# A change to a kernel

A Trainium2 kernel in raw Bass. Each change is traced through the code before it is run; then its result is given, and at the end why.

## The inputs

From the reference program:

~~~python
kernel_name = 'mk_vit_tower_d1_tok_img512_r4_fbbe28'
~~~

The reference program's inputs, by name, type and shape:

~~~text
x: float32 [8, 1, 128, 128]
L0_tok_W1_w: float32 [128, 256]
L0_tok_W1_b: float32 [128]
L0_tok_W1_sw: float32 [128, 256]
L0_tok_W1_sb: float32 [128]
L0_tok_W2_w: float32 [128, 256]
L0_tok_W2_b: float32 [128]
L0_tok_W2_sw: float32 [128, 256]
L0_tok_W2_sb: float32 [128]
L0_tok_W3_w: float32 [128, 128]
L0_tok_W3_b: float32 [128]
L0_tok_eps_in1: float32 [256]
L0_tok_eps_out1: float32 [128]
L0_tok_eps_in2: float32 [256]
L0_tok_eps_out2: float32 [128]
L0_attn_Wqkv: float32 [384, 128]
L0_attn_bqkv: float32 [384]
L0_attn_Wproj: float32 [128, 128]
L0_attn_bproj: float32 [128]
L0_ffn_ln_g: float32 [128]
L0_ffn_ln_b: float32 [128]
L0_ffn_wg_group: float32 [128, 4]
L0_ffn_wg_inner: float32 [4, 128, 8]
L0_ffn_W1: float32 [4, 8, 128, 512]
L0_ffn_b1: float32 [4, 8, 512]
L0_ffn_W2: float32 [4, 8, 512, 128]
L0_ffn_b2: float32 [4, 8, 128]
L0_ffn_gln_g: float32 [4, 128]
L0_ffn_gln_b: float32 [4, 128]
~~~

## The kernel

This version passes the check below. Parts that the changes do not touch are left out, as marked.

~~~python
from contextlib import ExitStack
import numpy as np
import concourse.bass as bass
from concourse import mybir
F32 = mybir.dt.float32
F16 = mybir.dt.float16
ALU = mybir.AluOpType
ACT = mybir.ActivationFunctionType
AX = mybir.AxisListType
P = 128
IMG, PIX, PATCH = 8, 128, 16
SIDE = PIX // PATCH
L = SIDE * SIDE
N = IMG * L
NC = N // P
FEAT = PATCH * PATCH
KF = FEAT // P
D = 128
HEADS = 8
HD = D // HEADS
G, E, H = 4, 8, 512
HC = H // P
SETS = G + 1
EPS = 1e-5
TINY = 2.0 ** -60
WCOLS = HC + 2 * H
WSPLIT = 4
AHEAD = 2
STEPS = E * HC
LAG = 6
OUT_LAG = 2
RING = 8
ACT_HIGH = (0, 2)
BACK_STEP = 9
Y_ROOT_STEP = 18
DVE_HEADS = 5
SEED_STEP = LAG + 2
PT_BANK = [6, 7, 0, 1]
def columns(parts):
    at, where = 0, {}
    for name, width in parts:
        where[name] = slice(at, at + width)
        at += width
# ... lines 44 to 50 stand in the diff
TOK_AT, TOK_W = columns(TOK_PARTS)
MID_AT, MID_W = columns(MID_PARTS)
FFN_AT, FFN_W = columns(FFN_PARTS)
def vit_tower(nc, tok_in, x_in, mid_in, ffn_in, experts, out):
    ctx = ExitStack()
    with ctx:
        def sb(name, shape, dt=F32):
            return ctx.enter_context(nc.sbuf_tensor(name, shape, dt))
        def sem(name):
            return ctx.enter_context(nc.semaphore(name))
        bank = [ctx.enter_context(nc.psum_tensor(f"bank{i}", [P, 512], F32)) for i in range(8)]
# ... lines 62 to 65 left out
        ffn = sb("ffn", [P, FFN_W])
        def tk(name):
            return tok[:, TOK_AT[name]]
        def md(name):
            return mid[:, MID_AT[name]]
        def ff(name):
            return ffn[:, FFN_AT[name]]
# ... lines 73 to 81 left out
        gate_u = sb("gate_u", [P, N])
        gate_n = sb("gate_n", [P, N])
        gate_d = sb("gate_d", [P, N])
        gate_r = sb("gate_r", [P, N])
        gated = sb("gated", [P, N])
        pe_b3 = sb("pe_b3", [P, D])
        h0 = sb("h0", [P, NC, D])
        h0_bproj = sb("h0_bproj", [P, NC, D])
        stats = sb("stats", [P, NC, 6])
        mv = sb("mv", [P, NC, 2])
        small = sb("small", [P, 8, NC])
        xhat = sb("xhat", [P, NC, D])
        xhatT = sb("xhatT", [P, N])
        rot_a = sb("rot_a", [P, 2, N])
        rot_b = sb("rot_b", [P, 2, N])
        qkT = sb("qkT", [P, 2, N])
# ... lines 98 to 109 stand in the diff
        zhat = sb("zhat", [P, NC, D])
        inpT = sb("inpT", [P, N])
        zT = sb("zT", [P, N])
        z_hi = sb("z_hi", [P, N], F16)
        z_lo = sb("z_lo", [P, N], F16)
# ... lines 115 to 122 left out
        gatesT = sb("gatesT", [SETS * E, N])
        out_acc = sb("out_acc", [P, NC, D])
        w_stage = sb("w_stage", [P, E, WCOLS])
        w_hi = sb("w_hi", [P, WSPLIT, 2 * H], F16)
        w_lo = sb("w_lo", [P, WSPLIT, 2 * H], F16)
# ... lines 128 to 142 stand in the diff
        iw_landed = [sem(f"iw_landed{i}") for i in range(E)]
        gates_stored, out_stored = sem("gates_stored"), sem("out_stored")
        dve_chain, act_chain, pool_chain = sem("dve_chain"), sem("act_chain"), sem("pool_chain")
        noise_ready, noise_root = sem("noise_ready"), sem("noise_root")
        weights_noisy = sem("weights_noisy")
        gate_mm, inner_mm = sem("gate_mm"), sem("inner_mm")
        cap_ready, u_ready = sem("cap_ready"), sem("u_ready")
        denom_ready, denom_inverse = sem("denom_ready"), sem("denom_inverse")
        gated_ready, h0_mm, h0_ready = sem("gated_ready"), sem("h0_mm"), sem("h0_ready")
        h0b_ready = sem("h0b_ready")
        var_ready, root_ready = sem("var_ready"), sem("root_ready")
        xhat_ready, xhatT_mm, xhatT_ready = sem("xhat_ready"), sem("xhatT_mm"), sem("xhatT_ready")
        qk_mm, v_mm = sem("qk_mm"), sem("v_mm")
# ... lines 156 to 163 stand in the diff
        inp_ready, inpT_mm, inpT_ready = sem("inp_ready"), sem("inpT_mm"), sem("inpT_ready")
        zhat_ready, zT_mm, zT_ready = sem("zhat_ready"), sem("zT_mm"), sem("zT_ready")
        z_hi_ready, z_lo_ready = sem("z_hi_ready"), sem("z_lo_ready")
        logits_mm, gap_ready, gap_exp = sem("logits_mm"), sem("gap_ready"), sem("gap_exp")
        gates_ready, gatesT_mm, gatesT_ready = sem("gates_ready"), sem("gatesT_mm"), sem("gatesT_ready")
        b2_mm, moe_seeded, seed_out_mm = sem("b2_mm"), sem("moe_seeded"), sem("seed_out_mm")
        w_hi_ready, w_lo_ready = sem("w_hi_ready"), sem("w_lo_ready")
        up_done, relu_done = sem("up_done"), sem("relu_done")
        act_hi_done = sem("act_hi_done")
# ... lines 173 to 179 stand in the diff
        def wide(ap, shape):
            return ap.to_broadcast(shape)
        def reuse(eng, signal, count):
            if not isinstance(count, int) or count > 0:
                eng.wait_ge(signal, count)
        @block.sync
        def _(sync):
# ... lines 187 to 190 left out
            sync.dma_start(ffn[:], ffn_in).then_inc(ffn_landed, 16)
# ... lines 192 to 194 left out
            sync.dma_start(gates_dram[:, :], gatesT[0:G * E, :]).then_inc(gates_stored, 16)
            sync.wait_ge(gates_stored, 16)
            for e in range(E):
                sync.dma_start(iw_rows[:, e, :], gates_dram[e:e + 1, :].to_broadcast([P, N])).then_inc(iw_landed[e], 16)
            with sync.Fori(1, G) as g:
                for e in range(E):
                    expert = sync.snap(g * E + e)
                    through, biased = sync.snap(g * E + (e + 1 - E)), sync.snap(g * STEPS + (HC * (e + 1) - STEPS))
                    sync.wait_ge(relu_done, biased)
                    sync.sem_inc(held, 1)
                    sync.dma_start(w_stage[:, e, :], experts[bass.ds(expert, 1), :, :].squeeze(0)).then_inc(w_landed[e], 16)
                    sync.wait_ge(o_gated_ready, through)
                    sync.sem_inc(held, 1)
                    sync.dma_start(iw_rows[:, e, :], gates_dram[bass.ds(expert, 1), :].to_broadcast([P, N])).then_inc(iw_landed[e], 16)
            for e in range(AHEAD):
# ... lines 210 to 218 stand in the diff
            pe.wait_ge(weights_noisy, 1)
            wn = w_noisy[:].rearrange("p (k w h) -> p k w h", k=KF, w=2)
            for w, done in ((0, gate_mm), (1, inner_mm)):
                for k in range(KF):
                    mm = nc.tensor.matmul(bank[w][:], wn[:, k, w, :], patches[:, k, :], start=(k == 0), stop=(k == KF - 1))
                mm.then_inc(done, 1)
            pe.wait_ge(mid_landed, 16)
            pe.wait_ge(gated_ready, 1)
            for c in range(NC):
                mm = nc.tensor.matmul(bank[2][:, c * P:(c + 1) * P], gated[:, c * P:(c + 1) * P], md("w3T"), start=True, stop=True)
            mm.then_inc(h0_mm, 1)
            for c in range(NC):
                pe.wait_ge(xhat_ready, c + 1)
                mm = nc.tensor.transpose(bank[3][:, c * P:(c + 1) * P], xhat[:, c, :], ident)
            mm.then_inc(xhatT_mm, 1)
            pe.wait_ge(xhatT_ready, 1)
            for i in range(4):
                w = mid[:, MID_AT["wqkvT"].start + i * D:MID_AT["wqkvT"].start + (i + 1) * D]
                nc.tensor.matmul(bank[4 + i][:], w, xhatT[:], start=True, stop=True).then_inc(qk_mm, 1)
# ... lines 238 to 245 stand in the diff
            pe.wait_ge(k_heads_dve, DVE_HEADS)
            pe.wait_ge(k_heads_act, HEADS - DVE_HEADS)
            pe.wait_ge(h0_ready, 1)
            for c in range(NC):
                for half in range(2):
                    b = 2 * c + half
                    mm = nc.tensor.matmul(bank[2 + c][half * L:(half + 1) * L, :], qkT[:, 0, b * L:(b + 1) * L],
                                          k_heads[:, b].rearrange("p h k -> p (h k)"), start=True, stop=True)
                mm.then_inc(scores_mm, 1)
# ... lines 255 to 276 stand in the diff
                mm = nc.tensor.transpose(bank[5][:, c * P:(c + 1) * P], zhat[:, c, :], ident)
            mm.then_inc(zT_mm, 1)
            for c in range(NC):
                pe.wait_ge(inp_ready, c + 1)
                mm = nc.tensor.transpose(bank[4][:, c * P:(c + 1) * P], inp[:, c, :], ident)
            mm.then_inc(inpT_mm, 1)
            pe.wait_ge(ffn_landed, 16)
            pe.wait_ge(inpT_ready, 1)
            for c in range(NC):
                nc.tensor.matmul(bank[6][:, c * G:(c + 1) * G], inpT[:, c * P:(c + 1) * P], ff("wg"), start=True, stop=True)
            pe.wait_ge(zT_ready, 1)
            for c in range(NC):
                mm = nc.tensor.matmul(bank[6][:, 128 + c * G * E:128 + (c + 1) * G * E], zT[:, c * P:(c + 1) * P], ff("wgi"), start=True, stop=True)
            mm.then_inc(logits_mm, 1)
            def up(g, s):
# ... lines 292 to 296 left out
                cols = slice(c * P, (c + 1) * P)
                nc.tensor.matmul(bank[c][:], w_hi[:, e % WSPLIT, cols], z_hi[:], start=True, stop=False)
                nc.tensor.matmul(bank[c][:], w_hi[:, e % WSPLIT, cols], z_lo[:], start=False, stop=False)
                nc.tensor.matmul(bank[c][:], w_lo[:, e % WSPLIT, cols], z_hi[:], start=False, stop=True).then_inc(up_done, 1)
            def down(g, s):
                e, c = divmod(s, HC)
                pe.wait_ge(split_done, g * STEPS + (s + 1))
                if c == 0:
                    reuse(pe, o_gated_ready, g * E + (e - 1))
                cols = slice(H + c * D, H + (c + 1) * D)
                o = bank[4 + e % 2]
                nc.tensor.matmul(o[:], w_hi[:, e % WSPLIT, cols], h_hi[:, e % 2, c, :], start=(c == 0), stop=False)
                nc.tensor.matmul(o[:], w_hi[:, e % WSPLIT, cols], h_lo[:, e % 2, c, :], start=False, stop=False)
                nc.tensor.matmul(o[:], w_lo[:, e % WSPLIT, cols], h_hi[:, e % 2, c, :], start=False, stop=(c == HC - 1)).then_inc(down_done, 1)
# ... lines 311 to 319 stand in the diff
                    mm = nc.tensor.transpose(bank[7][0:SETS * E, c * P:(c + 1) * P], gates[:, c].rearrange("p s e -> p (s e)"), ident)
                mm.then_inc(gatesT_mm, 1)
            def moe_bias(g):
                pe.wait_ge(gatesT_ready, 1)
                if g >= 2:
                    pe.wait_ge(moe_seeded, g - 1)
                b2 = ffn[0:SETS * E, FFN_AT["b2"].start + g * D:FFN_AT["b2"].start + (g + 1) * D]
                nc.tensor.matmul(bank[6 + g % 2][:], b2, gatesT[:], start=True, stop=True).then_inc(b2_mm, 1)
            def out_bias():
                pe.wait_ge(moe_seeded, G)
                for c in range(NC):
                    mm = nc.tensor.matmul(bank[7][:, c * P:(c + 1) * P], gatesT[:, c * P:(c + 1) * P],
                                          ffn[0:SETS * E, FFN_AT["gln_b"]], start=True, stop=True)
                mm.then_inc(seed_out_mm, 1)
            def group(g):
                for s in range(STEPS):
                    if isinstance(g, int):
# ... lines 337 to 346 left out
                        if s == SEED_STEP + 4 * G:
                            out_bias()
                    else:
                        up(g, s)
                        down(g, s - LAG)
                        if s == BACK_STEP:
                            back(g)
            group(0)
            with pe.Fori(1, G) as g:
# ... lines 356 to 362 stand in the diff
            def link(ins):
                chain[0] += 1
                ins.then_inc(act_chain, 1)
                act.wait_ge(act_chain, chain[0])
            def root(src, tmp, dst, ready):
                link(nc.scalar.activation(tmp, src, ACT.Ln))
                nc.scalar.activation(dst, tmp, ACT.Exp, scale=-0.5).then_inc(ready, 1)
            def split_hi(e):
                nc.scalar.activation(w_hi[:, e % WSPLIT, :], w_stage[:, e, HC:], ACT.Copy).then_inc(w_hi_ready, 1)
# ... lines 372 to 375 left out
            nc.scalar.activation(gate_u[:], gate_cap[:], ACT.Exp).then_inc(u_ready, 1)
            act.wait_ge(denom_ready, 1)
            link(nc.scalar.activation(gate_cap[:], gate_d[:], ACT.Ln))
            nc.scalar.activation(gate_r[:], gate_cap[:], ACT.Exp, scale=-1.0).then_inc(denom_inverse, 1)
# ... lines 380 to 382 left out
            act.wait_ge(var_ready, 1)
            root(small[:, 0, :], small[:, 1, :], small[:, 2, :], root_ready)
            act.wait_ge(xhatT_mm, 1)
            nc.scalar.activation(xhatT[:], bank[3][:], ACT.Copy).then_inc(xhatT_ready, 1)
            act.wait_ge(k_ready, 1)
# ... lines 388 to 401 stand in the diff
            for c in range(NC):
                nc.scalar.activation(inp[:, c, :], h1[:, c, :], ACT.Identity, scale=small[:, 6, c:c + 1], bias=small[:, 2, c:c + 1]).then_inc(inp_ready, 1)
            act.wait_ge(inpT_mm, 1)
            nc.scalar.activation(inpT[:], bank[4][:], ACT.Copy).then_inc(inpT_ready, 1)
            act.wait_ge(zT_ready, 1)
            nc.scalar.activation(z_hi[:], zT[:], ACT.Copy).then_inc(z_hi_ready, 1)
            act.wait_ge(gap_ready, 1)
            nc.scalar.activation(top[:, 5, :], top[:, 4, :], ACT.Exp).then_inc(gap_exp, 1)
            def y_root(g):
# ... lines 411 to 413 left out
                nc.scalar.activation(y_small[:, 1, :], y_small[:, 0, :], ACT.Ln).then_inc(y_root_ready, 1)
                act.wait_ge(y_root_ready, 2 * g - 1)
                nc.scalar.activation(y_small[:, 2, :], y_small[:, 1, :], ACT.Exp, scale=-0.5).then_inc(y_root_ready, 1)
            def group(g):
                for s in range(STEPS):
                    e, c = divmod(s, HC)
                    if isinstance(g, int) and s == LAG + 1:
                        act.wait_ge(gatesT_mm, 1)
                        nc.scalar.activation(gatesT[:], bank[7][0:SETS * E, :], ACT.Copy).then_inc(gatesT_ready, 1)
# ... lines 423 to 427 left out
                    act.wait_ge(up_done, g * STEPS + (s + 1))
                    reuse(act, split_done, g * STEPS + (s + 1 - RING))
                    nc.scalar.activation(relu[:, s % RING, :], bank[c][:], ACT.Relu, bias=w_stage[:, e, c:c + 1]).then_inc(relu_done, 1)
                    if c in ACT_HIGH:
                        reuse(act, down_done, g * STEPS + (s + 1 - 2 * HC))
                        act.wait_ge(relu_done, g * STEPS + (s + 1))
                        nc.scalar.activation(h_hi[:, e % 2, c, :], relu[:, s % RING, :], ACT.Copy).then_inc(act_hi_done, 1)
# ... lines 435 to 439 left out
            y_root(G)
        @block.gpsimd
        def _(pool):
            def split_lo(e):
                nc.gpsimd.tensor_tensor(w_lo[:, e % WSPLIT, :], w_stage[:, e, HC:], w_hi[:, e % WSPLIT, :], ALU.subtract).then_inc(w_lo_ready, 1)
            for e in range(AHEAD):
                pool.wait_ge(w_hi_ready, e + 1)
                split_lo(e)
            pool.wait_ge(mid_landed, 16)
            pool.wait_ge(h0_ready, 1)
# ... lines 450 to 460 stand in the diff
            nc.gpsimd.tensor_tensor(out_acc[:], h1[:], inp[:], ALU.add).then_inc(out_seeded, 1)
            def sum_output(g, e):
                if isinstance(g, int):
                    g, e = g + e // E, e % E
                if isinstance(g, int) and g == 0 and e in (0, E - 1):
                    pool.wait_ge(moe_seeded, G if e else 1)
                pool.wait_ge(o_gated_ready, g * E + (e + 1))
                if not (isinstance(g, int) and g == 0 and e == 0):
                    pool.wait_ge(o_summed, g * E + e)
                if isinstance(g, int):
                    acc = moeT[:, g, :]
                else:
                    acc = moeT[:, bass.ds(g + e // E, 1), :].rearrange("p a n -> p (a n)")
                pool.sem_inc(held, 1)
                nc.gpsimd.tensor_tensor(moe_sumT[:] if e % E == E - 1 else acc, acc, o_gated[:, e % 2, :], ALU.add).then_inc(o_summed, 1)
            def group(g):
                for e in range(E):
                    if not isinstance(g, int) or e >= OUT_LAG:
                        sum_output(g, e - OUT_LAG)
                    pool.wait_ge(w_hi_ready, g * E + (e + AHEAD + 1))
                    split_lo((e + AHEAD) % E)
# ... lines 482 to 488 stand in the diff
            chain = [0]
            def link(ins):
                chain[0] += 1
                ins.then_inc(dve_chain, 1)
                dve.wait_ge(dve_chain, chain[0])
            def newton(ve, y, t, out_):
                link(nc.vector.scalar_tensor_tensor(t, y, -0.5, y, ALU.mult, ALU.mult))
                link(nc.vector.tensor_tensor(t, t, ve, ALU.mult))
                link(nc.vector.scalar_tensor_tensor(out_, t, 1.5, y, ALU.add, ALU.mult))
            def token_stats(src):
                for c in range(NC):
                    ins = nc.vector.bn_stats(stats[:, c, :], src[:, c, :])
                link(ins)
                for c in range(NC):
                    ins = nc.vector.bn_aggr(mv[:, c, :], stats[:, c, :])
                link(ins)
                nc.vector.tensor_scalar(small[:, 0, :], mv[:, :, 1], EPS, None, ALU.add).then_inc(var_ready, 1)
            dve.wait_ge(tok_landed, 16)
            link(nc.vector.scalar_tensor_tensor(noise_abs[:], tok[:, 0:NOISE], -1.0, tok[:, 0:NOISE], ALU.mult, ALU.max))
            nc.vector.tensor_scalar(noise_abs[:], noise_abs[:], TINY, None, ALU.max).then_inc(noise_ready, 1)
            dve.wait_ge(noise_root, 1)
            link(nc.vector.tensor_tensor(noise_f[:], tok[:, 0:NOISE], noise_log[:], ALU.mult))
# ... lines 511 to 513 left out
            nc.vector.tensor_tensor(b_noisy[:], tk("sb"), f_out, ALU.mult).then_inc(dve_chain, 1)
# ... lines 515 to 518 left out
            for i in range(KF * 2):
                cols = slice(i * D, (i + 1) * D)
                ins = nc.vector.scalar_tensor_tensor(w_noisy[:, cols], w_noise[:, cols], f_in[:, i:i + 1], tk("w")[:, cols], ALU.mult, ALU.add)
            ins.then_inc(weights_noisy, 1)
# ... lines 523 to 525 left out
            nc.vector.tensor_scalar(gate_cap[:], bank[0][:], b_noisy[:, 0:1], 20.0, ALU.add, ALU.min).then_inc(cap_ready, 1)
            link(nc.vector.tensor_scalar(gate_in[:], bank[0][:], b_noisy[:, 0:1], None, ALU.add))
            dve.wait_ge(u_ready, 1)
            link(nc.vector.scalar_tensor_tensor(gate_n[:], gate_u[:], 2.0, gate_u[:], ALU.add, ALU.mult))
            nc.vector.tensor_scalar(gate_d[:], gate_n[:], 2.0, None, ALU.add).then_inc(denom_ready, 1)
            dve.wait_ge(inner_mm, 1)
            link(nc.vector.scalar_tensor_tensor(gate_in[:], bank[1][:], b_noisy[:, 1:2], gate_in[:], ALU.add, ALU.mult))
            link(nc.vector.tensor_tensor(gate_n[:], gate_n[:], gate_in[:], ALU.mult))
            dve.wait_ge(denom_inverse, 1)
            nc.vector.tensor_tensor(gated[:], gate_n[:], gate_r[:], ALU.mult).then_inc(gated_ready, 1)
            dve.wait_ge(h0_mm, 1)
            nc.vector.tensor_tensor(h0[:], bank[2][:].rearrange("p (c d) -> p c d", c=NC), pe_b3[:].unsqueeze(1).to_broadcast([P, NC, D]), ALU.add).then_inc(h0_ready, 1)
            dve.wait_ge(h0_ready, 1)
            token_stats(h0)
            dve.wait_ge(root_ready, 1)
            newton(small[:, 0, :], small[:, 2, :], small[:, 3, :], small[:, 6, :])
            for c in range(NC):
                nc.vector.tensor_scalar(xhat[:, c, :], h0[:, c, :], mv[:, c, 0:1], small[:, 6, c:c + 1], ALU.subtract, ALU.mult).then_inc(xhat_ready, 1)
            for n, (i, name, table) in enumerate([(0, "q", "cos"), (0, "qs", "sin"), (1, "k", "cos"), (1, "ks", "sin")]):
                src = {"q": 0, "qs": 1, "k": 2, "ks": 3}[name]
                dst = rot_a if table == "cos" else rot_b
                dve.wait_ge(qk_mm, src + 1)
                turned = (nc.vector.scalar_tensor_tensor(dst[:, i, :].rearrange("p (b l) -> p b l", b=IMG), bank[4 + src][:].rearrange("p (b l) -> p b l", b=IMG),
                                                    mid[:, MID_AT["bqkv"].start + src:MID_AT["bqkv"].start + src + 1],
                                                    md(table).unsqueeze(1).to_broadcast([P, IMG, L]), ALU.add, ALU.mult))
# ... lines 551 to 555 left out
                else:
                    link(turned)
                    nc.vector.tensor_tensor(qkT[:, i, :], rot_a[:, i, :], rot_b[:, i, :], ALU.add).then_inc(k_ready, 1)
                    dve.wait_ge(k_ready, 1)
                    for h in range(DVE_HEADS):
                        nc.vector.tensor_scalar(k_heads[:, :, h, :], qkT[:, 1, :].rearrange("p (b l) -> p b l", b=IMG),
                                                mid[:, MID_AT["headmask"].start + h:MID_AT["headmask"].start + h + 1], None, ALU.mult).then_inc(k_heads_dve, 1)
            for i in range(2):
# ... lines 564 to 600 stand in the diff
            flat = lambda t: t[:].rearrange("p c s e -> p (c s) e")
            spread = lambda ap: ap.unsqueeze(2).to_broadcast([P, NC * SETS, E])
            order = ff("order").unsqueeze(1).to_broadcast([P, NC * SETS, E])
            chain[0] += 2
            nc.vector.memset(logits[:, :, G, G:E], -1e30).then_inc(dve_chain, 1)
            dve.wait_ge(logits_mm, 1)
            nc.vector.tensor_copy(logits[:, :, G, 0:G], bank[6][:, 0:NC * G].rearrange("p (c g) -> p c g", c=NC)).then_inc(dve_chain, 1)
            link(nc.vector.tensor_copy(logits[:].rearrange("p c s e -> p c (s e)")[:, :, 0:G * E],
                                       bank[6][:, 128:128 + NC * G * E].rearrange("p (c x) -> p c x", c=NC)))
# ... lines 610 to 616 left out
            nc.vector.tensor_tensor(top[:, 4, :], top[:, 2, :], top[:, 0, :], ALU.subtract).then_inc(gap_ready, 1)
# ... lines 618 to 627 left out
            nc.vector.tensor_tensor(flat(gates), flat(first), flat(second), ALU.add).then_inc(gates_ready, 1)
            def seed(g):
                dve.wait_ge(b2_mm, g + 1)
                nc.vector.tensor_tensor(moeT[:, g, :], bank[6 + g % 2][:], zT[:], ALU.add).then_inc(moe_seeded, 1)
# ... lines 632 to 635 left out
            def high(g, s):
                e, c = divmod(s, HC)
                dve.wait_ge(relu_done, g * STEPS + (s + 1))
                reuse(dve, down_done, g * STEPS + (s + 1 - 2 * HC))
                nc.vector.tensor_copy(h_hi[:, e % 2, c, :], relu[:, s % RING, :]).then_inc(hi_done, 1)
            def low(g, s):
                e, c = divmod(s, HC)
                own = HC - len(ACT_HIGH)
                if c in ACT_HIGH:
                    dve.wait_ge(act_hi_done, g * (E * len(ACT_HIGH)) + (e * len(ACT_HIGH) + sorted(ACT_HIGH).index(c) + 1))
# ... lines 646 to 668 stand in the diff
                    dve.sem_inc(held, 1)
                    for c in range(NC):
                        ins = nc.vector.bn_aggr(y_mv[:, c, :], y_stats[:, c, :])
# ... lines 672 to 699 stand in the diff
                        high(g, s)
                    low(g, s)
                    if isinstance(g, int):
                        if s in SEED_AT:
# ... lines 704 to 706 left out
                    if s % HC == 2 and (s >= 2 * HC or not isinstance(g, int)):
                        gate_output(g, s // HC - 2)
                    if not isinstance(g, int) and s in Y_AT:
                        y_out(g, Y_AT[s])
            group(0)
# ... lines 712 to 718 stand in the diff
def shape_tables():
    pos = np.arange(L, dtype=np.float32)[:, None]
    div = np.exp(np.arange(0, D, 2, dtype=np.float32) * np.float32(-np.log(10000.0) / D)).astype(np.float32)
    ang = (pos * div).astype(np.float32)
    pe = np.stack([np.sin(ang), np.cos(ang)], axis=-1).reshape(L, D).astype(np.float32)
    freqs = (1.0 / np.float32(10000.0) ** (np.arange(0, HD, 2, dtype=np.float32) / HD)).astype(np.float32)
    turn = np.outer(np.arange(L, dtype=np.float32), freqs).astype(np.float32)
    dim = np.arange(D) % HD
    cos = np.cos(turn)[:, dim // 2].T.astype(np.float32)
# ... lines 728 to 730 left out
    parmask = (p[:, None] // L == (np.arange(D)[None, :] // HD) % 2).astype(np.float32)
# ... lines 732 to 734 left out
def kernel(**inputs):
# ... lines 736 to 739 left out
    def rows(v):
        return np.broadcast_to(v.reshape(1, -1), (P, v.size))
    def pack(parts, values):
        return np.ascontiguousarray(np.concatenate([values[n].reshape(P, w) for n, w in parts], axis=1))
# ... lines 744 to 746 left out
    tok = {
        "noise_in": np.stack([a["L0_tok_eps_in1"], a["L0_tok_eps_in2"]]).reshape(2, KF, P).transpose(2, 1, 0),
        "noise_out": np.stack([a["L0_tok_eps_out1"], a["L0_tok_eps_out2"]], axis=1),
        "noise_row": rows(np.stack([a["L0_tok_eps_out1"], a["L0_tok_eps_out2"]])),
        "b": np.stack([a["L0_tok_W1_b"], a["L0_tok_W2_b"]], axis=1),
        "sb": np.stack([a["L0_tok_W1_sb"], a["L0_tok_W2_sb"]], axis=1),
        "w": feat(a["L0_tok_W1_w"], a["L0_tok_W2_w"]),
        "sw": feat(a["L0_tok_W1_sw"], a["L0_tok_W2_sw"]),
    }
    swap = np.arange(D) ^ 1
    wq, wk, wv = a["L0_attn_Wqkv"].reshape(3, D, D)
    bq, bk, bv = a["L0_attn_bqkv"].reshape(3, D)
# ... lines 759 to 765 stand in the diff
    b2 = np.zeros((P, G, D), np.float32)
    for g in range(G):
        b2[g * E:(g + 1) * E, g] = a["L0_ffn_b2"][g]
    gln_b = np.zeros((P, D), np.float32)
    gln_b[G * E:G * E + G] = a["L0_ffn_gln_b"]
    ffn = {
        "wg": a["L0_ffn_wg_group"], "wgi": a["L0_ffn_wg_inner"].transpose(1, 0, 2), "ln_g": a["L0_ffn_ln_g"],
        "ln_b": a["L0_ffn_ln_b"], "order": t["order"], "gln_g": rows(a["L0_ffn_gln_g"]), "gln_b": gln_b, "b2": b2,
# ... lines 774 to 786 left out
~~~

## The check

Each version is built for the chip and then run in the instruction-level simulator with its race detector on. The run must end, and the outputs must be finite and agree with the reference within bounds. A version can fail by a data race, a semaphore race, a deadlock, NaN or inf, wrong values, a read of memory that it has not written, or a refusal by the build. The simulator fills memory that was never written with NaN and refuses most reads of bytes that still belong to an earlier tile.

## Change 1, to the kernel above

~~~diff
--- before.py
+++ after.py
@@ -44,7 +44,7 @@
     return where, at
 TOK_PARTS = [("noise_in", KF * 2), ("noise_out", 2), ("noise_row", 2 * D), ("b", 2), ("sb", 2), ("w", KF * 2 * D),
              ("sw", KF * 2 * D)]
-MID_PARTS = [("w3T", D), ("b3", D), ("pe", D), ("ident", D), ("wqkvT", 5 * D), ("bqkv", 4), ("bv", 1),
+MID_PARTS = [("w3T", D), ("b3", D), ("pe", D), ("ident", D), ("wqkvT", 5 * D), ("bqkv", 4), ("bv_row", D), ("ones", L),
              ("cos", L), ("sin", L), ("headmask", HEADS), ("parmask", D), ("wprojT", D), ("bproj", D)]
 FFN_PARTS = [("wg", G), ("wgi", G * E), ("ln_g", 1), ("ln_b", 1), ("order", E), ("gln_g", G * D), ("gln_b", D),
              ("b2", G * D)]
@@ -98,12 +98,11 @@
         k_heads = sb("k_heads", [P, IMG, HEADS, L])
         v_heads = sb("v_heads", [P, IMG, D])
         row_max = sb("row_max", [P, NC, HEADS])
-        row_sum = sb("row_sum", [P, NC, HEADS])
-        row_inv = sb("row_inv", [P, NC, HEADS])
         shifted = sb("shifted", [P, NC, HEADS * L])
         probs_both = sb("probs_both", [P, 2, NC, HEADS * L])
         probs, probsT = probs_both[:, 0], probs_both[:, 1]
-        probs_n = sb("probs_n", [P, NC, HEADS * L])
+        h_lo_store = sb("h_lo_store", [P, NC, N])
+        sum_log, sum_inv = gate_u, gate_r
         attnT = sb("attnT", [P, N])
         h1 = sb("h1", [P, NC, D])
         inp = sb("inp", [P, NC, D])
@@ -128,15 +127,14 @@
         iw_rows = k_heads[:].rearrange("p b h k -> p (b h k)").rearrange("p (e n) -> p e n", e=E)
         relu = probs_both[:].rearrange("p t c n -> p (t c) n")
         h_hi = shifted[:].rearrange("p c n -> p (c n)").bitcast(F16).rearrange("p (t c n) -> p t c n", t=2, c=HC)
-        h_lo = probs_n[:].rearrange("p c n -> p (c n)").bitcast(F16).rearrange("p (t c n) -> p t c n", t=2, c=HC)
+        h_lo = h_lo_store[:].rearrange("p c n -> p (c n)").bitcast(F16).rearrange("p (t c n) -> p t c n", t=2, c=HC)
         o_gated = sb("o_gated", [P, 2, N])
         moeT = sb("moeT", [P, G, N])
         moe_sumT = sb("moe_sumT", [P, N])
         y_stats = sb("y_stats", [P, NC, 6])
         y_mv = sb("y_mv", [P, NC, 2])
         y_small = sb("y_small", [P, 6, NC])
-        y_hat = sb("y_hat", [P, NC, D])
-        y_scaled = sb("y_scaled", [P, NC, D])
+        y_gain = sb("y_gain", [P, NC, D])
         x_landed = sem("x_landed")
         tok_landed, mid_landed, ffn_landed = sem("tok_landed"), sem("mid_landed"), sem("ffn_landed")
         w_landed = [sem(f"w_landed{i}") for i in range(E)]
@@ -156,8 +154,7 @@
         rot_ready, q_ready, k_ready = sem("rot_ready"), sem("q_ready"), sem("k_ready")
         k_heads_dve, k_heads_act, v_ready = sem("k_heads_dve"), sem("k_heads_act"), sem("v_ready")
         scores_mm, shifted_ready, probs_ready = sem("scores_mm"), sem("shifted_ready"), sem("probs_ready")
-        inv_ready, probs_normed = sem("inv_ready"), sem("probs_normed")
-        last_probs_normed = sem("last_probs_normed")
+        sums_mm, sums_inverse = sem("sums_mm"), sem("sums_inverse")
         probsT_mm, probsT_ready = sem("probsT_mm"), sem("probsT_ready")
         attn_mm, attn_ready, proj_mm = sem("attn_mm"), sem("attn_ready"), sem("proj_mm")
         shift_ready, out_seeded = sem("shift_ready"), sem("out_seeded")
@@ -173,7 +170,7 @@
         hi_done, split_done, down_done = sem("hi_done"), sem("split_done"), sem("down_done")
         o_gated_ready, o_summed = sem("o_gated_ready"), sem("o_summed")
         yT_mm, y_var_ready, y_root_ready, yT_read = sem("yT_mm"), sem("y_var_ready"), sem("y_root_ready"), sem("yT_read")
-        out_ready = sem("out_ready")
+        out_ready, last_gated = sem("out_ready"), sem("last_gated")
         held = sem("held")
         ident = md("ident")
         block = ctx.enter_context(nc.Block())
@@ -210,9 +207,10 @@
                 sync.wait_ge(w_lo_ready, (G - 1) * E + e + 1)
                 sync.wait_ge(relu_done, (G - 1) * STEPS + HC * (e + 1))
                 sync.dma_start(w_stage[:, e, 0:HC], experts[e, :, 0:HC]).then_inc(w_landed[e], 16)
-            sync.wait_ge(out_ready, 1)
-            sync.dma_start(out.rearrange("(c p) d -> p c d", p=P), out_acc[:]).then_inc(out_stored, 16)
-            sync.wait_ge(out_stored, 16)
+            for half in range(2):
+                sync.wait_ge(out_ready, 2 * half + 2)
+                sync.dma_start(out.rearrange("(c p) d -> p c d", p=P)[:, 2 * half:2 * half + 2], out_acc[:, 2 * half:2 * half + 2]).then_inc(out_stored, 16)
+            sync.wait_ge(out_stored, 32)
         @block.tensor
         def _(pe):
             pe.wait_ge(x_landed, 16)
@@ -238,8 +236,9 @@
             wv = mid[:, MID_AT["wqkvT"].start + 4 * D:MID_AT["wqkvT"].start + 5 * D]
             for b in range(IMG):
                 for half in range(2):
-                    mm = nc.tensor.matmul(bank[b // 4][half * L:(half + 1) * L, (b % 4) * D:(b % 4 + 1) * D],
-                                          xhatT[:, b * L:(b + 1) * L], wv, start=True, stop=True)
+                    v = bank[b // 4][half * L:(half + 1) * L, (b % 4) * D:(b % 4 + 1) * D]
+                    nc.tensor.matmul(v, xhatT[:, b * L:(b + 1) * L], wv, start=True, stop=False)
+                    mm = nc.tensor.matmul(v, md("ones")[0:1], md("bv_row")[0:1], start=False, stop=True)
                 if b % 4 == 3:
                     mm.then_inc(v_mm, 1)
             pe.wait_ge(q_ready, 1)
@@ -255,22 +254,26 @@
             pe.wait_ge(v_ready, 2)
             for c in range(NC + 1):
                 if c < NC:
-                    pe.wait_ge(probs_normed if c < NC - 1 else last_probs_normed, c + 1 if c < NC - 1 else 1)
+                    pe.wait_ge(probs_ready, c + 1)
                     for hp in range(4):
-                        mm = nc.tensor.transpose(bank[PT_BANK[c]][:, hp * P:(hp + 1) * P], probs_n[:, c, hp * P:(hp + 1) * P], ident)
+                        mm = nc.tensor.transpose(bank[PT_BANK[c]][:, hp * P:(hp + 1) * P], probs[:, c, hp * P:(hp + 1) * P], ident)
                     mm.then_inc(probsT_mm, 1)
                 if c >= 1:
                     pe.wait_ge(probsT_ready, c)
+                    for hp in range(4):
+                        mm = nc.tensor.matmul(bank[3][hp * 32:(hp + 1) * 32, (c - 1) * P:c * P], md("parmask")[:, hp * 32:(hp + 1) * 32],
+                                              probsT[:, c - 1, hp * P:(hp + 1) * P], start=True, stop=True)
+                    mm.then_inc(sums_mm, 1)
                     for half in range(2):
                         b = 2 * (c - 1) + half
                         for hp in range(4):
                             mm = nc.tensor.matmul(bank[2][hp * 32:(hp + 1) * 32, b * L:(b + 1) * L],
                                                   v_heads[:, b, hp * 32:(hp + 1) * 32],
                                                   probsT[:, c - 1, hp * P + half * L:hp * P + (half + 1) * L], start=True, stop=True)
-            mm.then_inc(attn_mm, 1)
-            pe.wait_ge(attn_ready, 1)
-            for c in range(NC):
-                mm = nc.tensor.matmul(bank[3][:, c * P:(c + 1) * P], attnT[:, c * P:(c + 1) * P], md("wprojT"), start=True, stop=True)
+                    mm.then_inc(attn_mm, 1)
+            for c in range(NC):
+                pe.wait_ge(attn_ready, c // 2 + 1)
+                mm = nc.tensor.matmul(bank[4][:, c * P:(c + 1) * P], attnT[:, c * P:(c + 1) * P], md("wprojT"), start=True, stop=True)
             mm.then_inc(proj_mm, 1)
             for c in range(NC):
                 pe.wait_ge(zhat_ready, c + 1)
@@ -311,9 +314,15 @@
             def back(g):
                 pe.wait_ge(o_summed, g * E)
                 for c in range(NC):
-                    mm = nc.tensor.transpose(bank[6][:, c * P:(c + 1) * P],
-                                             moe_sumT[:, c * P:(c + 1) * P], ident)
-                mm.then_inc(yT_mm, 1)
+                    nc.tensor.transpose(bank[6][:, c * P:(c + 1) * P], moe_sumT[:, c * P:(c + 1) * P], ident).then_inc(yT_mm, 1)
+            def back_last():
+                pe.wait_ge(o_summed, G * E - 1)
+                for c in range(NC):
+                    nc.tensor.matmul(bank[6][:, c * P:(c + 1) * P], moeT[:, G - 1, c * P:(c + 1) * P], ident, start=(c == 0), stop=False)
+                for c in range(NC):
+                    pe.wait_ge(last_gated, c + 1)
+                    nc.tensor.matmul(bank[6][:, c * P:(c + 1) * P], o_gated[:, (E - 1) % 2, c * P:(c + 1) * P], ident,
+                                     start=False, stop=True).then_inc(yT_mm, 1)
             def gates_turn():
                 pe.wait_ge(gates_ready, 1)
                 for c in range(NC):
@@ -356,7 +365,7 @@
                 group(g)
             for s in range(-LAG, 0):
                 down(G, s)
-            back(G)
+            back_last()
         @block.scalar
         def _(act):
             chain = [0]
@@ -388,14 +397,22 @@
             for h in range(DVE_HEADS, HEADS):
                 nc.scalar.activation(k_heads[:, :, h, :], qkT[:, 1, :].rearrange("p (b l) -> p b l", b=IMG), ACT.Copy,
                                      scale=mid[:, MID_AT["headmask"].start + h:MID_AT["headmask"].start + h + 1]).then_inc(k_heads_act, 1)
+            def turned_out(c):
+                act.wait_ge(probsT_mm, c + 1)
+                nc.scalar.activation(probsT[:, c, :], bank[PT_BANK[c]][:], ACT.Copy).then_inc(probsT_ready, 1)
+            def inverse_sums(half):
+                cols = slice(half * N // 2, (half + 1) * N // 2)
+                act.wait_ge(sums_mm, 2 * half + 2)
+                link(nc.scalar.activation(sum_log[:, cols], bank[3][:, cols], ACT.Ln))
+                nc.scalar.activation(sum_inv[:, cols], sum_log[:, cols], ACT.Exp, scale=-1.0).then_inc(sums_inverse, 1)
             for c in range(NC):
                 act.wait_ge(shifted_ready, c + 1)
                 nc.scalar.activation(probs[:, c, :], shifted[:, c, :], ACT.Exp, scale=float(HD) ** -0.5).then_inc(probs_ready, 1)
-                for t in {2: (0,), 3: (1, 2, 3)}.get(c, ()):
-                    act.wait_ge(probsT_mm, t + 1)
-                    nc.scalar.activation(probsT[:, t, :], bank[PT_BANK[t]][:], ACT.Copy).then_inc(probsT_ready, 1)
-            act.wait_ge(attn_mm, 1)
-            nc.scalar.activation(attnT[:], bank[2][:], ACT.Identity, bias=md("bv")).then_inc(attn_ready, 1)
+                if c >= 1:
+                    turned_out(c - 1)
+            turned_out(NC - 1)
+            inverse_sums(0)
+            inverse_sums(1)
             act.wait_ge(var_ready, 3)
             root(small[:, 0:2, :], small[:, 2:4, :], small[:, 4:6, :], root_ready)
             act.wait_ge(shift_ready, 1)
@@ -450,11 +467,6 @@
             nc.gpsimd.tensor_tensor(h0_bproj[:], h0[:], md("bproj").unsqueeze(1).to_broadcast([P, NC, D]), ALU.add).then_inc(h0b_ready, 1)
             pool.wait_ge(rot_ready, 2)
             nc.gpsimd.tensor_tensor(qkT[:, 0, :], rot_a[:, 0, :], rot_b[:, 0, :], ALU.add).then_inc(q_ready, 1)
-            for c in range(NC - 1):
-                pool.wait_ge(inv_ready, c + 1)
-                nc.gpsimd.tensor_tensor(probs_n[:, c, :].rearrange("p (h k) -> p h k", h=HEADS),
-                                        probs[:, c, :].rearrange("p (h k) -> p h k", h=HEADS),
-                                        wide(row_inv[:, c, :].unsqueeze(2), [P, HEADS, L]), ALU.mult).then_inc(probs_normed, 1)
             pool.wait_ge(z_hi_ready, 1)
             nc.gpsimd.tensor_tensor(z_lo[:], zT[:], z_hi[:], ALU.subtract).then_inc(z_lo_ready, 1)
             pool.wait_ge(inp_ready, NC)
@@ -482,7 +494,7 @@
             group(0)
             with pool.Fori(1, G) as g:
                 group(g)
-            for e in range(-OUT_LAG, 0):
+            for e in range(-OUT_LAG, -1):
                 sum_output(G, e)
         @block.vector
         def _(dve):
@@ -564,37 +576,29 @@
                 dve.wait_ge(v_mm, i + 1)
                 nc.vector.tensor_tensor(v_heads[:, 4 * i:4 * i + 4, :], bank[i][:].rearrange("p (b d) -> p b d", b=4),
                                         md("parmask").unsqueeze(1).to_broadcast([P, 4, D]), ALU.mult).then_inc(v_ready, 1)
-            def soft_sum(c):
-                dve.wait_ge(probs_ready, c + 1)
-                link(nc.vector.tensor_reduce(row_sum[:, c, :], probs[:, c, :].rearrange("p (h k) -> p h k", h=HEADS), AX.X, ALU.add))
-                nc.vector.reciprocal(row_inv[:, c, :], row_sum[:, c, :]).then_inc(inv_ready, 1)
             for c in range(NC):
                 dve.wait_ge(scores_mm, c + 1)
                 s3 = bank[2 + c][:].rearrange("p (h k) -> p h k", h=HEADS)
                 link(nc.vector.tensor_reduce(row_max[:, c, :], s3, AX.X, ALU.max))
                 nc.vector.tensor_tensor(shifted[:, c, :].rearrange("p (h k) -> p h k", h=HEADS), s3,
                                         wide(row_max[:, c, :].unsqueeze(2), [P, HEADS, L]), ALU.subtract).then_inc(shifted_ready, 1)
-                if c >= 1:
-                    soft_sum(c - 1)
-            soft_sum(NC - 1)
-            dve.wait_ge(inv_ready, NC)
-            nc.vector.tensor_tensor(probs_n[:, NC - 1, :].rearrange("p (h k) -> p h k", h=HEADS),
-                                    probs[:, NC - 1, :].rearrange("p (h k) -> p h k", h=HEADS),
-                                    wide(row_inv[:, NC - 1, :].unsqueeze(2), [P, HEADS, L]), ALU.mult).then_inc(last_probs_normed, 1)
+            for half in range(2):
+                cols = slice(half * N // 2, (half + 1) * N // 2)
+                dve.wait_ge(attn_mm, 2 * half + 2)
+                dve.wait_ge(sums_inverse, half + 1)
+                nc.vector.tensor_tensor(attnT[:, cols], bank[2][:, cols], sum_inv[:, cols], ALU.mult).then_inc(attn_ready, 1)
             dve.wait_ge(proj_mm, 1)
             dve.wait_ge(h0b_ready, 1)
-            link(nc.vector.tensor_tensor(h1[:], bank[3][:].rearrange("p (c d) -> p c d", c=NC), h0_bproj[:], ALU.add))
+            link(nc.vector.tensor_tensor(h1[:], bank[4][:].rearrange("p (c d) -> p c d", c=NC), h0_bproj[:], ALU.add))
             token_stats(h1)
-            dve.wait_ge(var_ready, 2)
-            link(nc.vector.reciprocal(small[:, 7, :], small[:, 0, :]))
-            link(nc.vector.tensor_tensor(small[:, 7, :], small[:, 7, :], mv[:, :, 1], ALU.mult))
-            nc.vector.tensor_scalar(small[:, 1, :], small[:, 7, :], EPS, None, ALU.add).then_inc(var_ready, 1)
+            nc.vector.tensor_scalar(small[:, 1, :], mv[:, :, 1], 1.0 + EPS, EPS * EPS, ALU.mult, ALU.add).then_inc(var_ready, 1)
             dve.wait_ge(root_ready, 2)
+            dve.wait_ge(var_ready, 3)
             newton(small[:, 0:2, :], small[:, 4:6, :], small[:, 2:4, :], small[:, 6:8, :])
-            nc.vector.scalar_tensor_tensor(small[:, 2, :], mv[:, :, 0], -1.0, small[:, 6, :], ALU.mult, ALU.mult).then_inc(shift_ready, 1)
-            link(nc.vector.tensor_tensor(small[:, 3, :], small[:, 6, :], small[:, 7, :], ALU.mult))
-            for c in range(NC):
-                nc.vector.tensor_scalar(zhat[:, c, :], h1[:, c, :], mv[:, c, 0:1], small[:, 3, c:c + 1], ALU.subtract, ALU.mult).then_inc(zhat_ready, 1)
+            for c in range(NC):
+                nc.vector.tensor_scalar(zhat[:, c, :], h1[:, c, :], mv[:, c, 0:1], small[:, 7, c:c + 1], ALU.subtract, ALU.mult).then_inc(zhat_ready, 1)
+                if c == 0:
+                    nc.vector.scalar_tensor_tensor(small[:, 2, :], mv[:, :, 0], -1.0, small[:, 6, :], ALU.mult, ALU.mult).then_inc(shift_ready, 1)
             dve.wait_ge(ffn_landed, 16)
             dve.wait_ge(zT_mm, 1)
             nc.vector.tensor_scalar(zT[:], bank[5][:], ff("ln_g"), ff("ln_b"), ALU.mult, ALU.add).then_inc(zT_ready, 1)
@@ -646,23 +650,30 @@
                 else:
                     dve.wait_ge(hi_done, g * (E * own) + (e * own + [x for x in range(HC) if x not in ACT_HIGH].index(c) + 1))
                 nc.vector.tensor_tensor(h_lo[:, e % 2, c, :], relu[:, s % RING, :], h_hi[:, e % 2, c, :], ALU.subtract).then_inc(split_done, 1)
+            def gate_last():
+                dve.wait_ge(down_done, G * STEPS)
+                dve.wait_ge(iw_landed[E - 1], G * 16)
+                dve.wait_ge(o_summed, G * E - 2)
+                for c in range(NC):
+                    cols = slice(c * P, (c + 1) * P)
+                    nc.vector.tensor_tensor(o_gated[:, (E - 1) % 2, cols], bank[4 + (E - 1) % 2][:, cols], iw_rows[:, E - 1, cols], ALU.mult).then_inc(last_gated, 1)
             def gate_output(g, e):
                 dve.wait_ge(down_done, g * STEPS + HC * (e + 1))
                 dve.wait_ge(iw_landed[e % E], g * 16 + (16 if e >= 0 else 0))
                 reuse(dve, o_summed, g * E + (e - 1))
                 nc.vector.tensor_tensor(o_gated[:, e % 2, :], bank[4 + e % 2][:], iw_rows[:, e % E, :], ALU.mult).then_inc(o_gated_ready, 1)
             y3 = bank[6][:].rearrange("p (c d) -> p c d", c=NC)
-            YLINKS = 9
-            Y_PARTS = 6
-            Y_AT = {12: 0, 16: 1, 20: 2, 24: 3, 28: 4, 30: 5}
+            YLINKS = 8
+            Y_PARTS = 5
+            Y_AT = {12: 0, 16: 1, 20: 2, 24: 3, 28: 4}
             SEED_AT = {8: 0, 12: 1, 16: 2, 20: 3}
             def y_link(ins, g, n):
                 ins.then_inc(yT_read, 1)
                 dve.wait_ge(yT_read, g * YLINKS + (n + 1 - YLINKS))
             def y_out(g, part):
                 if part == 0:
-                    dve.wait_ge(yT_mm, g)
                     for c in range(NC):
+                        dve.wait_ge(yT_mm, (g - 1) * NC + (c + 1))
                         ins = nc.vector.bn_stats(y_stats[:, c, :], y3[:, c, :])
                     y_link(ins, g, 0)
                 if part == 1:
@@ -672,28 +683,30 @@
                     y_link(ins, g, 1)
                     nc.vector.tensor_scalar(y_small[:, 0, :], y_mv[:, :, 1], EPS, None, ALU.add).then_inc(y_var_ready, 1)
                 if part == 2:
+                    for c in range(NC):
+                        if isinstance(g, int):
+                            gain = ffn[:, FFN_AT["gln_g"].start + (g - 1) * D:FFN_AT["gln_g"].start + g * D]
+                        else:
+                            gain = ff("gln_g").rearrange("p (g d) -> p g d", g=G)[:, bass.ds(g - 1, 1), :].rearrange("p a d -> p (a d)")
+                        ins = nc.vector.scalar_tensor_tensor(y_gain[:, c, :], y3[:, c, :], y_mv[:, c, 0:1], gain, ALU.subtract, ALU.mult)
+                    y_link(ins, g, 2)
+                if part == 3:
                     dve.wait_ge(y_root_ready, 2 * g)
                     y = y_small[:, 2, :]
-                    y_link(nc.vector.scalar_tensor_tensor(y_small[:, 3, :], y, -0.5, y, ALU.mult, ALU.mult), g, 2)
-                    y_link(nc.vector.tensor_tensor(y_small[:, 3, :], y_small[:, 3, :], y_small[:, 0, :], ALU.mult), g, 3)
-                    y_link(nc.vector.scalar_tensor_tensor(y_small[:, 4, :], y_small[:, 3, :], 1.5, y, ALU.add, ALU.mult), g, 4)
+                    y_link(nc.vector.scalar_tensor_tensor(y_small[:, 3, :], y, -0.5, y, ALU.mult, ALU.mult), g, 3)
+                    y_link(nc.vector.tensor_tensor(y_small[:, 3, :], y_small[:, 3, :], y_small[:, 0, :], ALU.mult), g, 4)
+                    y_link(nc.vector.scalar_tensor_tensor(y_small[:, 4, :], y_small[:, 3, :], 1.5, y, ALU.add, ALU.mult), g, 5)
                     if isinstance(g, int):
                         gw = gates[:, :, G, g - 1]
                     else:
                         gw = gates[:, :, G, bass.ds(g - 1, 1)].rearrange("p c a -> p (c a)")
-                    y_link(nc.vector.tensor_tensor(y_small[:, 5, :], y_small[:, 4, :], gw, ALU.mult), g, 5)
-                if part == 3:
+                    y_link(nc.vector.tensor_tensor(y_small[:, 5, :], y_small[:, 4, :], gw, ALU.mult), g, 6)
+                if part == 4:
                     for c in range(NC):
-                        ins = nc.vector.tensor_scalar(y_hat[:, c, :], y3[:, c, :], y_mv[:, c, 0:1], y_small[:, 5, c:c + 1], ALU.subtract, ALU.mult)
-                    y_link(ins, g, 6)
-                if part == 4:
-                    if isinstance(g, int):
-                        gain = ffn[:, FFN_AT["gln_g"].start + (g - 1) * D:FFN_AT["gln_g"].start + g * D].unsqueeze(1)
-                    else:
-                        gain = ff("gln_g").rearrange("p (g d) -> p g d", g=G)[:, bass.ds(g - 1, 1), :]
-                    y_link(nc.vector.tensor_tensor(y_scaled[:], y_hat[:], gain.to_broadcast([P, NC, D]), ALU.mult), g, 7)
-                if part == 5:
-                    y_link(nc.vector.tensor_tensor(out_acc[:], out_acc[:], y_scaled[:], ALU.add), g, 8)
+                        ins = nc.vector.scalar_tensor_tensor(out_acc[:, c, :], y_gain[:, c, :], y_small[:, 5, c:c + 1], out_acc[:, c, :], ALU.mult, ALU.add)
+                        if isinstance(g, int) and c < NC - 1:
+                            ins.then_inc(out_ready, 1)
+                    y_link(ins, g, 7)
             def group(g):
                 for s in range(STEPS):
                     if s % HC not in ACT_HIGH:
@@ -712,7 +725,7 @@
             with dve.Fori(1, G) as g:
                 group(g)
             gate_output(G, -2)
-            gate_output(G, -1)
+            gate_last()
             for part in range(Y_PARTS):
                 y_out(G, part)
             nc.vector.engine_nop().then_inc(out_ready, 1)
@@ -759,7 +772,7 @@
     mid = {
         "w3T": a["L0_tok_W3_w"].T, "b3": rows(a["L0_tok_W3_b"]), "pe": t["pe"], "ident": t["ident"],
         "wqkvT": np.concatenate([wq.T, wq[swap].T, wk.T, wk[swap].T, wv.T], axis=1),
-        "bqkv": np.stack([bq, bq[swap], bk, bk[swap]], axis=1), "bv": bv,
+        "bqkv": np.stack([bq, bq[swap], bk, bk[swap]], axis=1), "bv_row": rows(bv), "ones": np.ones((P, L), np.float32),
         "cos": t["cos"], "sin": t["sin"], "headmask": t["headmask"], "parmask": t["parmask"],
         "wprojT": a["L0_attn_Wproj"].T, "bproj": rows(a["L0_attn_bproj"]),
     }
~~~

### Trace

1. Hunks in order.
- MID_PARTS: `bv` becomes `bv_row` (D) and `ones` (L).
- SBUF: `row_sum`, `row_inv`, `probs_n`, `y_hat`, `y_scaled` go. `h_lo_store` and `y_gain` arrive, and `sum_log, sum_inv = gate_u, gate_r`.
- Semaphores: `inv_ready`, `probs_normed`, `last_probs_normed` go. `sums_mm`, `sums_inverse`, `last_gated` arrive.
- sync: the output leaves in two DMAs on `out_ready` 2 and 4.
- PE: the v bias becomes a K=1 matmul (banks 0, 1). Sums go to bank 3, `attn_mm` counts per chunk, the projection moves to bank 4. `back` counts per chunk, and `back_last` accumulates in bank 6.
- ACT: `turned_out`, `inverse_sums`. Pool: normalisation and the last `sum_output` go.
- DVE: normalisation moves to `attnT`; variance algebra changes; `gate_last`; `y_out` has five parts.
- Host: packing of `bv_row` and `ones`.

2. Space and packing. `mid` grows by 191 fp32, or 764 bytes per partition. `h_lo_store` replaces `probs_n`, `y_gain` replaces `y_hat`, and `y_scaled` frees 2048 bytes, so the total shrinks. `rows(bv)` is [P, D] and `ones` is [P, L], as `pack` reshapes them.

3. V bias. Each 64-row by 128-column block gets `start=True, stop=False`, then K=1 `start=False`. The second matmul adds where the first set the bits. The next block's start clears bits only, and the earlier block is already complete, so its data stays. The bias is masked by `parmask` with v. Softmax weights sum to 1 after division, so the bias returns unchanged. This closes.

4. Sums. `parmask` column d selects keys with p // L == (d // HD) % 2, so `bank[3]` row d receives that head's sum for queries of chunk c-1. The columns match `bank[2]`, where b = 2(c-1)+half. All four quadrants are written, and each sum is at least 1 because the row maximum was subtracted, so `Ln` is finite. The reuse of `gate_u` and `gate_r` follows DVE's reads of them, through `gated_ready` and the later chain.

5. Do the first sums meet score reads in bank 3? At PE trip c=1, `pe.wait_ge(probs_ready, 2)` follows ACT's wait on `shifted_ready` 2, which follows DVE's last read of bank 3. Bank 2 is covered the same way. Bank 4 (scores of c=2) is free by the projection. This closes.

6. Is the softmax loop free of a cycle? ACT computes exp 0, exp 1, `turned_out(0)`, exp 2, `turned_out(1)`, exp 3, `turned_out(2)`, `turned_out(3)`. PE turns 0, turns 1, waits `probsT_ready` 1, and so on. Every wait has an earlier source. No deadlock.

7. Does ACT read bank 3 while PE writes it? `inverse_sums(0)` waits only for `act.wait_ge(sums_mm, 2)`. PE trip c=3 issues the sums of chunk 2 after `probsT_ready` 3. Trip c=4 waits for `probsT_ready` 4, which the copy in `turned_out(3)` raises, then writes `bank[3][..., 384:512]` in all four quadrants. That copy is directly ahead of `inverse_sums(0)` on ACT, and `sums_mm` is already at least 2, since PE passed chunks 0 and 1 before turning chunk 3. The same event therefore releases ACT's Ln read of `bank[3][:, 0:256]` and PE's write of columns 384:512. The columns are disjoint and the bank and quadrants are shared; nothing orders the two. The Trainium skill's PSUM page states that two engines on one bank × quadrant at once raise PSUM_COLLISION even at disjoint columns, and says to guard by bank × quadrant.

8. Does bank 2 have the same fault? DVE's half 0 waits for `attn_mm` 2 and `sums_inverse` 1, then reads `bank[2][:, 0:256]`. PE may still be writing chunk 3 at columns 384:512; only half 1 waits for `attn_mm` 4. This is a second unordered pair on a bank, though ACT's Ln and Exp delay it.

9. The projection waits `attn_ready` c//2+1 and writes bank 4, while DVE may be reading bank 2. These are different banks. DVE reads bank 4 after `proj_mm`, once all four chunks are done.

10. Variance algebra. 1/sqrt(v+eps) times 1/sqrt(v/(v+eps)+eps) is 1/sqrt(v(1+eps)+eps²), which is what `small[:, 1]` feeds. `var_ready` reaches 2 in `token_stats` and 3 in the new line. ACT waits for 3 and DVE for both. `small[:, 2]`, newton's scratch, is rewritten after the final link. Values agree.

11. Last expert. `sum_output(G, -2)` takes `o_summed` to 31 = G*E-1, the count `back_last` waits for. `gate_last` reuses slot 1, whose earlier reader, expert 29, is covered by `o_summed` 30. `iw_landed[7]` reaches 64. `start=(c == 0)` clears bank 6's bits, chunks 1 to 3 overwrite, and the `o_gated` matmuls add onto set bits. By these bits the result is correct.

12. Y counts. `yT_mm` gains 4 per group, and DVE waits (g-1)*4+c+1, so g=1 asks 1..4, g=3 asks 9..12 and G asks 13..16. Links 0 to 7 give `YLINKS = 8`. `y_gain` is written in part 2 and read in part 4, with links between. Does the per-chunk wait guard bank 6? At `yT_mm` 1, DVE's `bn_stats` on chunk 0 may run while PE transposes chunk 1 into the same bank. In `back_last`, chunk c+1 likewise has no order against DVE's read of chunk c. This repeats step 7 on bank 6.

13. Output. `out_ready` gets 1, 2, 3 from chunks 0 to 2 and 4 from the nop after `y_link`. The first DMA reads chunks 0 and 1 at 2, the second chunks 2 and 3 at 4. The final wait of 32 is the full count of both DMAs. This closes.

14. Weighing. Arithmetic, counts and slots close. Byte ranges never overlap without an order, so a detector that compares bytes alone would pass this. Banks 3, 2 and 6 are each read by one engine while PE writes other columns of the same quadrants. Bank 3 is met first, and one ACT completion releases both sides together, so the overlap is likely on any schedule. The forecast is a PSUM bank conflict; the remaining doubt is how finely the check judges PSUM accesses.

Verdict before the run: it fails with a data race (chance of passing: 32 in 100).

### Result

The version failed with a data race.

~~~text
PsumBankConflict: PSUM bank conflict (core 0): Activation READ(bank3) and the earlier PE WRITE(bank3) both use PSUM bank 3, partitions 0-31, and nothing orders them: the earlier instruction is PE instruction #97 and engine Activation is only synchronized with PE instructions through #96.
Prior Instruction I-370 :  PE Matmult wait:S[probsT_ready]>=3 out=[dt.float32@bank3_set+256:[[512, 32], [1, 128]]] in=[dt.float32@probs_both_set+3072:[[4096, 128], [1, 128]], dt.float32@mid_set+1484:[[1868, 128], [1, 32]]] start_tensor_calc=True stop_tensor_calc=True tile_size=(128, 32) tile_position=(0, 0) 
Current Instruction I-1165 : ACT Activation wait:S[sums_mm]>=2 out=[dt.float32@gate_u_set:[[512, 128], [1, 256]]] in=[dt.float32@bank3_set:[[512, 128], [1, 256]], 0, 1, 0] func=ActivationFunctionType.Ln  update:S[act_chain]++1
~~~

## Why change 1 failed

Another version passed the same check. Against the failing version (the hunks that bear on the fault; 2 others are left out):

~~~diff
--- before.py
+++ after.py
@@ -36,6 +36,7 @@
 DVE_HEADS = 5
 SEED_STEP = LAG + 2
 PT_BANK = [6, 7, 0, 1]
+ATTN_BANK, SUM_BANK = [2, 4], [3, 5]
 def columns(parts):
     at, where = 0, {}
     for name, width in parts:
@@ -261,20 +262,19 @@
                 if c >= 1:
                     pe.wait_ge(probsT_ready, c)
                     for hp in range(4):
-                        mm = nc.tensor.matmul(bank[3][hp * 32:(hp + 1) * 32, (c - 1) * P:c * P], md("parmask")[:, hp * 32:(hp + 1) * 32],
+                        mm = nc.tensor.matmul(bank[SUM_BANK[(c - 1) // 2]][hp * 32:(hp + 1) * 32, (c - 1) * P:c * P], md("parmask")[:, hp * 32:(hp + 1) * 32],
                                               probsT[:, c - 1, hp * P:(hp + 1) * P], start=True, stop=True)
                     mm.then_inc(sums_mm, 1)
                     for half in range(2):
                         b = 2 * (c - 1) + half
                         for hp in range(4):
-                            mm = nc.tensor.matmul(bank[2][hp * 32:(hp + 1) * 32, b * L:(b + 1) * L],
+                            mm = nc.tensor.matmul(bank[ATTN_BANK[(c - 1) // 2]][hp * 32:(hp + 1) * 32, b * L:(b + 1) * L],
                                                   v_heads[:, b, hp * 32:(hp + 1) * 32],
                                                   probsT[:, c - 1, hp * P + half * L:hp * P + (half + 1) * L], start=True, stop=True)
                     mm.then_inc(attn_mm, 1)
             for c in range(NC):
                 pe.wait_ge(attn_ready, c // 2 + 1)
-                mm = nc.tensor.matmul(bank[4][:, c * P:(c + 1) * P], attnT[:, c * P:(c + 1) * P], md("wprojT"), start=True, stop=True)
-            mm.then_inc(proj_mm, 1)
+                nc.tensor.matmul(bank[SUM_BANK[c // 2]][:, c * P:(c + 1) * P], attnT[:, c * P:(c + 1) * P], md("wprojT"), start=True, stop=True).then_inc(proj_mm, 1)
             for c in range(NC):
                 pe.wait_ge(zhat_ready, c + 1)
                 mm = nc.tensor.transpose(bank[5][:, c * P:(c + 1) * P], zhat[:, c, :], ident)
@@ -318,10 +318,10 @@
             def back_last():
                 pe.wait_ge(o_summed, G * E - 1)
                 for c in range(NC):
-                    nc.tensor.matmul(bank[6][:, c * P:(c + 1) * P], moeT[:, G - 1, c * P:(c + 1) * P], ident, start=(c == 0), stop=False)
+                    nc.tensor.matmul(bank[c][:, 0:P], moeT[:, G - 1, c * P:(c + 1) * P], ident, start=True, stop=False)
                 for c in range(NC):
                     pe.wait_ge(last_gated, c + 1)
-                    nc.tensor.matmul(bank[6][:, c * P:(c + 1) * P], o_gated[:, (E - 1) % 2, c * P:(c + 1) * P], ident,
+                    nc.tensor.matmul(bank[c][:, 0:P], o_gated[:, (E - 1) % 2, c * P:(c + 1) * P], ident,
                                      start=False, stop=True).then_inc(yT_mm, 1)
             def gates_turn():
                 pe.wait_ge(gates_ready, 1)
@@ -403,7 +403,7 @@
             def inverse_sums(half):
                 cols = slice(half * N // 2, (half + 1) * N // 2)
                 act.wait_ge(sums_mm, 2 * half + 2)
-                link(nc.scalar.activation(sum_log[:, cols], bank[3][:, cols], ACT.Ln))
+                link(nc.scalar.activation(sum_log[:, cols], bank[SUM_BANK[half]][:, cols], ACT.Ln))
                 nc.scalar.activation(sum_inv[:, cols], sum_log[:, cols], ACT.Exp, scale=-1.0).then_inc(sums_inverse, 1)
             for c in range(NC):
                 act.wait_ge(shifted_ready, c + 1)
@@ -586,11 +586,16 @@
                 cols = slice(half * N // 2, (half + 1) * N // 2)
                 dve.wait_ge(attn_mm, 2 * half + 2)
                 dve.wait_ge(sums_inverse, half + 1)
-                nc.vector.tensor_tensor(attnT[:, cols], bank[2][:, cols], sum_inv[:, cols], ALU.mult).then_inc(attn_ready, 1)
-            dve.wait_ge(proj_mm, 1)
+                nc.vector.tensor_tensor(attnT[:, cols], bank[ATTN_BANK[half]][:, cols], sum_inv[:, cols], ALU.mult).then_inc(attn_ready, 1)
             dve.wait_ge(h0b_ready, 1)
-            link(nc.vector.tensor_tensor(h1[:], bank[4][:].rearrange("p (c d) -> p c d", c=NC), h0_bproj[:], ALU.add))
-            token_stats(h1)
+            for half in range(2):
+                cs = slice(2 * half, 2 * half + 2)
+                dve.wait_ge(proj_mm, 2 * half + 2)
+                link(nc.vector.tensor_tensor(h1[:, cs], bank[SUM_BANK[half]][:].rearrange("p (c d) -> p c d", c=NC)[:, cs], h0_bproj[:, cs], ALU.add))
+                for c in range(2 * half, 2 * half + 2):
+                    ins = nc.vector.bn_stats(stats[:, c, :], h1[:, c, :])
+            link(ins)
+            variance()
             nc.vector.tensor_scalar(small[:, 1, :], mv[:, :, 1], 1.0 + EPS, EPS * EPS, ALU.mult, ALU.add).then_inc(var_ready, 1)
             dve.wait_ge(root_ready, 2)
             dve.wait_ge(var_ready, 3)
@@ -662,7 +667,8 @@
                 dve.wait_ge(iw_landed[e % E], g * 16 + (16 if e >= 0 else 0))
                 reuse(dve, o_summed, g * E + (e - 1))
                 nc.vector.tensor_tensor(o_gated[:, e % 2, :], bank[4 + e % 2][:], iw_rows[:, e % E, :], ALU.mult).then_inc(o_gated_ready, 1)
-            y3 = bank[6][:].rearrange("p (c d) -> p c d", c=NC)
+            def y_chunk(g, c):
+                return bank[c][:, 0:P] if isinstance(g, int) else bank[6][:, c * P:(c + 1) * P]
             YLINKS = 8
             Y_PARTS = 5
             Y_AT = {12: 0, 16: 1, 20: 2, 24: 3, 28: 4}
@@ -673,8 +679,8 @@
             def y_out(g, part):
                 if part == 0:
                     for c in range(NC):
-                        dve.wait_ge(yT_mm, (g - 1) * NC + (c + 1))
-                        ins = nc.vector.bn_stats(y_stats[:, c, :], y3[:, c, :])
+                        dve.wait_ge(yT_mm, (g - 1) * NC + (c + 1) if isinstance(g, int) else g * NC)
+                        ins = nc.vector.bn_stats(y_stats[:, c, :], y_chunk(g, c))
                     y_link(ins, g, 0)
                 if part == 1:
                     dve.sem_inc(held, 1)
@@ -688,7 +694,7 @@
                             gain = ffn[:, FFN_AT["gln_g"].start + (g - 1) * D:FFN_AT["gln_g"].start + g * D]
                         else:
                             gain = ff("gln_g").rearrange("p (g d) -> p g d", g=G)[:, bass.ds(g - 1, 1), :].rearrange("p a d -> p (a d)")
-                        ins = nc.vector.scalar_tensor_tensor(y_gain[:, c, :], y3[:, c, :], y_mv[:, c, 0:1], gain, ALU.subtract, ALU.mult)
+                        ins = nc.vector.scalar_tensor_tensor(y_gain[:, c, :], y_chunk(g, c), y_mv[:, c, 0:1], gain, ALU.subtract, ALU.mult)
                     y_link(ins, g, 2)
                 if part == 3:
                     dve.wait_ge(y_root_ready, 2 * g)
~~~

`inverse_sums(0)` waits for `sums_mm` 2 and then reads `bank[3][:, 0:256]`, while every chunk's sums go to bank 3. ACT's latest PE knowledge is `probsT_mm` 4 from `turned_out(3)`. In trip c=3, PE issues the transposes of chunk 3 first and the sums of chunk 2 after them, so that wait very likely covers PE through #96. Write #97 is a chunk 2 sum: `bank3_set+256`, `probs_both_set+3072` = 2048 + 2·512, wait `probsT_ready` 3. `sums_mm` 2 covers only chunks 0 and 1. Columns are disjoint, but bank 3, partitions 0-31 are shared.

The deciding rule stands in both the message and the Trainium skill's PSUM page: two engines on one bank × quadrant need an order, whatever the columns.

The repair puts chunks 2 and 3 in bank 5 through `SUM_BANK` and reads each half from its own bank. `ATTN_BANK` does the same for DVE's read, and each projection half reuses its `SUM_BANK` bank only after `attn_ready`. That cures the overlap.

A chip could be harmed too (not run): where the two accesses overlap in time, the page gives PSUM_COLLISION and mostly wrong read data. The chunk 2 write may have finished, but chunk 3's sums and the Ln start from the same ACT completion.

The trace in hindsight. The forecast was right, and step 7 decided it. Step 7 singled out chunk 3's columns `384:512`; the message names chunk 2, at 256, whose issue step 7 recorded without testing its order. Both writes are unordered against the Ln. The result settles step 14's doubt: disjoint columns do not satisfy the checker. Steps 8 and 12 named further pairs, on banks 2 and 6, which the message does not report (not run). The passing version has neither: `ATTN_BANK` splits the attention, the loop waits `g * NC`, and the last group uses `bank[c]`. No step rested on left-out lines.

To carry over. When a PSUM read that waited for all writes is moved to a partial count, list the other engine's later writes to that same bank and quadrant; disjoint columns do not make them safe.
